# A change to a kernel

A Trainium2 kernel in raw Bass for eight cores. Each change is traced through the code before it is run; then its result is given, and at the end why.

## The inputs

From the reference program:

~~~python
kernel_name = 'mk_early_fusion_d4_tok_img1024_r4_436ead'
~~~

The reference program's inputs, by name, type and shape, before any split over the cores:

~~~text
x: float32 [4, 1, 512, 256]
txt: float32 [4, 32, 256]
L0_tok_W_qkv: float32 [256, 768]
L0_tok_b_qkv: float32 [768]
L0_tok_W_out: float32 [256, 256]
L0_tok_b_out: float32 [256]
L0_tok_ln_gamma: float32 [256]
L0_tok_ln_beta: float32 [256]
L0_attn_Wqkv: float32 [768, 256]
L0_attn_Wout: float32 [256, 256]
L0_attn_alpha: float32 [16, 8]
L0_attn_beta: float32 [16, 8]
L0_ffn_t_emb: float32 [4, 256]
L0_ffn_sw1: float32 [256, 512]
L0_ffn_sb1: float32 [512]
L0_ffn_sw3: float32 [256, 512]
L0_ffn_sb3: float32 [512]
L0_ffn_sw2: float32 [512, 256]
L0_ffn_sb2: float32 [256]
L0_ffn_w1: float32 [8, 256, 256]
L0_ffn_b1: float32 [8, 256]
L0_ffn_w2: float32 [8, 256, 256]
L0_ffn_b2: float32 [8, 256]
L1_attn_Wq: float32 [256, 256]
L1_attn_Wk: float32 [256, 256]
L1_attn_Wv: float32 [256, 256]
L1_attn_Wo: float32 [256, 256]
L1_ffn_enc_w: float32 [256, 512]
L1_ffn_enc_b: float32 [512]
L1_ffn_s2c_w: float32 [512, 64]
L1_ffn_s2c_b: float32 [64]
L1_ffn_r_w1: float32 [64, 64]
L1_ffn_r_b1: float32 [64]
L1_ffn_r_w2: float32 [64, 8]
L1_ffn_r_b2: float32 [8]
L1_ffn_e_w1: float32 [8, 64, 256]
L1_ffn_e_b1: float32 [8, 256]
L1_ffn_e_w2: float32 [8, 256, 64]
L1_ffn_e_b2: float32 [8, 64]
L1_ffn_c2s_w: float32 [64, 512]
L1_ffn_c2s_b: float32 [512]
L1_ffn_dec_w: float32 [512, 256]
L1_ffn_dec_b: float32 [256]
L1_ffn_ln_g: float32 [256]
L1_ffn_ln_b: float32 [256]
L2_attn_Wq: float32 [256, 1024]
L2_attn_Wk: float32 [256, 1024]
L2_attn_Wv: float32 [256, 1024]
L2_attn_Wr: float32 [1024, 256]
L2_ffn_ln1_g: float32 [256]
L2_ffn_ln1_b: float32 [256]
L2_ffn_Wqkv: float32 [256, 768]
L2_ffn_bqkv: float32 [768]
L2_ffn_Wo: float32 [256, 256]
L2_ffn_bo: float32 [256]
L2_ffn_ln2_g: float32 [256]
L2_ffn_ln2_b: float32 [256]
L2_ffn_gate_w: float32 [256, 8]
L2_ffn_W1: float32 [8, 256, 1024]
L2_ffn_b1: float32 [8, 1024]
L2_ffn_W2: float32 [8, 1024, 256]
L2_ffn_b2: float32 [8, 256]
L2_ffn_rW1: float32 [256, 1024]
L2_ffn_rb1: float32 [1024]
L2_ffn_rW2: float32 [1024, 256]
L2_ffn_rb2: float32 [256]
L2_ffn_coef_w: float32 [256, 2]
L2_ffn_coef_b: float32 [2]
L3_attn_ln_g: float32 [256]
L3_attn_ln_b: float32 [256]
L3_attn_w_qkv: float32 [768, 256]
L3_attn_b_qkv: float32 [768]
L3_attn_w_ent: float32 [1, 256]
L3_attn_b_ent: float32 [1]
L3_attn_w_out: float32 [256, 256]
L3_attn_b_out: float32 [256]
L3_ffn_w12: float32 [8, 1024, 256]
L3_ffn_w3: float32 [8, 256, 512]
L3_ffn_gate_w: float32 [8, 256]
~~~

## The kernel

This version passes the check below. Parts that the changes do not touch are left out, as marked.

~~~python
import concourse.bass as bass
from concourse import mybir
from collections import namedtuple
from contextlib import ExitStack, contextmanager
from itertools import takewhile
F32 = mybir.dt.float32
BF16 = mybir.dt.bfloat16
F32R = mybir.dt.float32r
ALU = mybir.AluOpType
ACT = mybir.ActivationFunctionType
AX = mybir.AxisListType
P = 128
# ... lines 13 to 15 left out
T = S_IMG + S_TXT
# ... lines 17 to 24 left out
E = 8
BANK = 512
VW = 32
PART_ROWS = 96
MAX_ROW = 96
MAX_PARTS = 2
RING = 6
# ... lines 32 to 61 left out
    at, out = 0, {}
# ... lines 63 to 91 left out
def stage(nc, env, label):
    block, new_sem = env["layer"]
    with ExitStack() as scope:
        def sb(name, shape, dt):
            return scope.enter_context(nc.sbuf_tensor(f"{label}_{name}", shape, dt))
# ... lines 97 to 106 left out
def layer_norm(nc, env, label, src, dst, n, eps, gamma=None, beta=None, add_to=None,
# ... lines 108 to 110 left out
    pieces = [(0, half), (half, n)]
    square, log, rstd, rstd2 = env["square"], env["log"], env["rstd"], env["rstd2"]
    with stage(nc, env, label) as (block, sb, sem):
# ... lines 114 to 137 left out
        def _(pe):
            def projection(i, mc):
                a, b = pieces[i]
# ... lines 141 to 143 left out
            def mean(i):
                a, b = pieces[i]
# ... lines 146 to 151 left out
            def variance(i):
                a, b = pieces[i]
# ... lines 154 to 185 left out
        def _(act):
            act.preload_act_table_set("natural_log_exp_and_others")
            for i, (a, b) in enumerate(pieces):
# ... lines 189 to 208 left out
        def _(dve):
            chain = Chain(dve, step)
            def add(i, mc):
                a, b = pieces[i]
# ... lines 213 to 225 left out
            for i, (a, b) in enumerate(pieces):
# ... lines 227 to 234 left out
            for i, (a, b) in enumerate(pieces):
# ... lines 236 to 262 left out
            if again and dst is not dst2:
                a, b = pieces[1]
# ... lines 265 to 267 left out
        if again and dst is not dst2:
            @block.gpsimd
            def _(pool):
                a, b = pieces[0]
# ... lines 272 to 289 left out
def attention_order(wide, poly, bias, heads, nch, nqch, parts, in_prob, in_smax):
# ... lines 291 to 293 left out
    def maxima(g, h):
        return [] if poly else [("smax", g, h + 1 - in_smax[t], t) for t in range(nqch) if (h + 1) % in_smax[t] == 0]
    def ahead(g):
        out = stacks(g, 0) + stacks(g, 1) + maxima(g, 0) + stacks(g, 2) + maxima(g, 1) + stacks(g, 3)
        return out + (maxima(g, 2) + [("mrow", g, 0)] + maxima(g, 3) if not poly else [])
    def sums(g, t, part):
        last = t == nch - 1 and part == parts[t] - 1
        return [("av", g, t, part)] + ([("ocopy", g)] if last else [])
# ... lines 302 to 306 left out
        before, due = None, []
# ... lines 308 to 331 left out
    else:
        sides = "kqb" if bias else "kq"
        steps += [("dense", side, 0) for side in sides]
        first = ahead(0)
        two = 2 * len(stacks(0, 0))
        steps += [("value", t, 0) for t in range(2)] + first[:two]
        steps += mixed(first[two:], [("value", t, 0) for t in range(2, nch)] +
                       ([] if bias else [("dense", side, 1) for side in sides]))
        deferred = [] if poly else [("mrow", 0, 2)]
        waiting, due, since, to_norm = [], [], 0, []
        for g in range(groups):
            probs = [("prob", g, t, h) for t in range(nch) for h in range(0, heads, in_prob[t])]
# ... lines 344 to 347 left out
            for s in main:
# ... lines 349 to 358 left out
                if t == 0 and h == 1:
                    steps += deferred
                    deferred = [] if poly else [("mrow", g + 1, 2)]
                since += 1
                if waiting and since >= 2 and (t < nch - 1 or g + 1 == groups or nqch > 4 and not poly):
# ... lines 364 to 366 left out
                if h + in_prob[t] == heads:
# ... lines 368 to 379 left out
def attention(nc, env, label, x, n, wqkv, out, causal=False, poly=False, bias=False, wide=False,
# ... lines 381 to 390 left out
    mrows = P if bias else PART_ROWS
# ... lines 392 to 394 left out
    toks, qtoks = windows(n), windows(m)
    nch, nqch = len(toks), len(qtoks)
    hard = causal and not wide
    kind16 = "own" if own else "soft" if wide else "hard"
# ... lines 399 to 408 left out
    def key_end(t):
        return min(P * (t + 1) * n // m, n) if hard else n
    def q_start(t):
        return P * t * m // n if hard else 0
    in_prob = [max(k for k in ((1, 2, 4) if hard else (1,)) if k == 1 or k * (m - q_start(t)) <= BANK)
               for t in range(nch)]
    in_smax = [2 if hard and 2 * key_end(t) <= BANK else 1 for t in range(nqch)]
    steps = attention_order(wide, poly, bias, heads, nch, nqch, [len(q_pieces(t)) for t in range(nch)],
                            in_prob, in_smax)
    block_uses = [heads // k for k in in_prob]
    def probs_of(block_no, h=0):
        g, t = divmod(block_no, nch)
        return g * sum(block_uses) + sum(block_uses[:t]) + -(-h // in_prob[t])
    def columns_of(step):
# ... lines 423 to 425 left out
        if kind == "smax":
            return in_smax[step[3]] * key_end(step[3])
        if kind == "prob":
            return in_prob[step[2]] * (m - q_start(step[2]))
        return {"value": BANK, "mrow": BANK * min(heads, 2), "norm": m, "project": 2 * KC * BANK}[kind]
    place, held_by, ring_at, fills = {}, [None] * RING, 0, [0] * RING
    for step in steps:
# ... lines 433 to 436 left out
        first = ring_at if ring_at + count <= RING else 0
        fills[first] += 1
        before = {held_by[k] for k in range(first, first + count)} - {None}
        place[step[-1]] = first, count, fills[first], sorted(before)
        held_by[first:first + count] = [step[-1]] * count
        ring_at = (first + count) % RING
    def pieces_of(use, a, b):
        first, count, _, _ = place[use]
        w = (b - a) // count
        return [(first + i, a + i * w, a + i * w + w) for i in range(count)]
    def over(use, lo, hi, total):
        first, count, _, _ = place[use]
        return ps[lo:hi, first:first + count, 0:total // count]
# ... lines 450 to 455 left out
    with stage(nc, env, label) as (block, sb, sem):
# ... lines 457 to 459 left out
        k_bufs = groups if paired else 2
        kst = [sb(f"kst{i}", [P, pairs if paired else heads, n], F32R) for i in range(k_bufs)]
        qst = [sb(f"qst{i}", [P, heads, m], F32R) for i in range(2)]
        kst2 = [sb(f"kst2_{i}", [P, heads, n], F32R) for i in range(2)] if wide else kst
        qst2 = [sb(f"qst2_{i}", [P, heads, m], F32R) for i in range(2)] if wide else qst
# ... lines 465 to 497 left out
        def q_by_act(g):
            return g == 0 and not wide and not poly
        def stack_of(h):
            return h // 2 if paired else h
# ... lines 502 to 511 left out
        def mask_parts(pieces, window, stretch):
            start, lo = window
            zero, first, end = (int(k * stretch) for k in (start, start + lo, start + P))
            return [(bank, a, max(a, first), min(b, end), zero) for bank, a, b in pieces if max(a, first) < min(b, end)]
# ... lines 516 to 529 left out
        def _(pe):
# ... lines 531 to 539 left out
            def from_tokens(step, pieces):
                side, use = step[1], step[-1]
                for bank, a, b in pieces:
# ... lines 543 to 547 left out
                    off = (first_key if side == "k" else 0) + ((step[2] * heads + step[3]) * hd if wide else step[2] * P)
                    for c in range(KC):
                        mm = pe.matmul(ps[:, bank, 0:b - a], wqkv[:, c, off:off + P], tokens_of(side, c, a, b),
                                       start=(c == 0), stop=(c == KC - 1))
                return mm
            of_tokens = [(step, pieces_of(step[-1], 0, across(step[1]))) for step in leading]
            for step, pieces in of_tokens:
                if step[1] == "b":
                    from_tokens(step, pieces).then_inc(ready(step[-1])[0], 1)
            for loaded in weights_loaded:
                pe.wait_ge(loaded.sem, loaded.whole)
            if x_ready:
                pe.wait_ge(x_ready.sem, x_ready.half)
            for step, pieces in of_tokens:
                if step[1] != "b" and len(pieces) == 2:
                    from_tokens(step, pieces[:1])
            if x_ready:
                pe.wait_ge(x_ready.sem, x_ready.whole)
            for step, pieces in of_tokens:
                if step[1] != "b":
                    from_tokens(step, pieces[-1:]).then_inc(ready(step[-1])[0], 1)
            first_av = next(k for k, step in enumerate(steps) if step[0] == "av")
            idled = False
            for no, step in enumerate(steps):
                kind, use = step[0], step[-1]
                if no < len(leading):
                    continue
                if kind not in UNPLACED:
                    for earlier in place[use][3]:
                        if no < first_av and not bias and kind_of[earlier][0] == "dense":
                            if x_ready and x_ready.banks and not idled:
                                pe.wait_ge(*x_ready.banks)
                            idled = True
                            keep_busy(pe, env, RING, 6 if nth[earlier] == KC else 3)
                        pe.wait_ge(last_reader[kind_of[earlier]], nth[earlier])
                if kind == "project":
                    project(range(step[1]))
                elif kind == "project_more":
                    project(range(step[1], groups - 1))
                elif kind == "dense":
                    from_tokens(step, pieces_of(use, 0, across(step[1]))).then_inc(ready(use)[0], 1)
                elif kind == "value":
                    _, t, w, _ = step
                    a = toks[t][0]
                    width = 512 if wide else D + (1 if gate else 0)
                    off = 2 * NH * HD2 + w * BANK if wide else 2 * D
                    for c in range(KC):
                        mm = pe.matmul(ps[:, place[use][0], 0:width], x[:, c, a:a + P],
                                       wqkv[:, c, off:off + width], start=(c == 0), stop=(c == KC - 1))
                    mm.then_inc(ready(use)[0], 1)
                elif kind == "stack":
                    _, side, g, h, _ = step
                    head = g * heads + h
                    if not wide and head % 8 == 0:
                        pe.wait_ge(low_ready[side], head // 8 + 1)
                        if bias and side == "q":
                            pe.wait_ge(low_ready["b"], head // 8 + 1)
                    if wide:
                        from_tokens(step, pieces_of(use, 0, across(side))).then_inc(ready(use)[0], 1)
                        continue
                    for bank, a, b in pieces_of(use, 0, across(side)):
                        chain = [(side, 0, high), (side, 1, low)]
                        if bias and side == "q":
                            chain += [("b", 0, high), ("b", 1, low)]
                        for j, (s, no, part) in enumerate(chain):
                            pick = env["pick_parts"]("p" if paired else s, no, head % 8)
                            mm = pe.matmul(ps[0:pick.shape[1], bank, 0:b - a], pick,
                                           part[s][:, head // 8, a:b], start=(j == 0), stop=(j == len(chain) - 1),
                                           skip_group_check=True)
                    mm.then_inc(ready(use)[0], 1)
                elif kind == "smax":
                    _, g, h0, t, _ = step
                    a = qtoks[t][0]
                    if t in (0, in_smax.index(1)):
                        h = h0 + in_smax[t] - 1
                        pe.wait_ge(*k_ready(g, h))
                        pe.wait_ge(q_stacked, g + 1 if wide else g * heads + h + 1)
                        if g < (1 if paired else 2) and h0 == 0:
                            if wide:
                                pe.wait_ge(fixes_loaded[g], 32)
# ... lines 628 to 637 stand in the diff
                                          start=True, stop=False, skip_group_check=True)
# ... lines 639 to 645 stand in the diff
                    _, g, h, _ = step
                    pe.wait_ge(mparts_ready, g * pairs + h // 2 + 1)
                    for i in range(min(heads, 2)):
                        out16 = ps[:, place[use][0] + i, :].bitcast(BF16)
                        for t, (a, lo) in enumerate(qtoks):
                            mm = pe.transpose(out16[MAX_ROW:MAX_ROW + MAX_PARTS, a + lo:a + P],
                                              mparts[g % 2][lo:P, t, h + i, :], c16("ident")[lo:P, lo:P])
                    mm.then_inc(ready(use)[0], 1)
                elif kind == "prob":
                    _, g, t, h0, _ = step
                    a = toks[t][0]
                    if t == 0:
                        if poly:
                            pe.wait_ge(*k_ready(g, h0))
                            pe.wait_ge(q_stacked, g * heads + h0 + 1)
                        else:
# ... lines 662 to 671 stand in the diff
                                          start=True, stop=False, skip_group_check=True)
# ... lines 673 to 679 stand in the diff
                    _, g, t, part = step
                    lo = toks[t][1]
                    block_no = g * nch + t
                    if part == 0:
                        if block_no == 0:
                            pe.wait_ge(values_ready if gate else values_read, nch * (2 if wide else 1))
                        pe.wait_ge(masked if poly else exps_ready, probs_of(block_no + 1))
                        earlier = g - (2 if cut == m else 1)
                        if t == 0 and earlier >= 0:
                            pe.wait_ge(sums_copied, earlier + 1)
                    start, stop = t == 0, t == nch - 1
                    i, u, v = q_pieces(t)[part]
                    o = u - (cut if i else 0)
                    for h in range(heads):
                        mm = pe.matmul(ps[sum_rows * h:sum_rows * h + sum_rows, sum_bank(g, i), o:o + v - u],
                                       value[lo:P, t, g * heads + h, :],
                                       prob[lo:P, (block_no % prob_bufs) * heads + h, u:v], start=start, stop=stop,
                                       skip_group_check=True)
                    if part == len(q_pieces(t)) - 1:
                        mm.then_inc(probs_used, 1)
                elif kind == "norm":
                    _, g, _ = step
                    pe.wait_ge(sums_copied, g + 1)
                    if wide:
                        pe.wait_ge(summed, (g + 1) * (nch - 1) * heads)
                    for bank, a, b in pieces_of(use, 0, m):
                        if wide:
                            for h in range(heads):
                                mm = pe.matmul(ps[HD2 * h:HD2 * h + HD2, bank, 0:b - a], c32("mean")[:, 0:HD2],
                                               ksum[:, g % 2, h, a:b], start=True, stop=True, skip_group_check=True)
                            continue
                        mm = pe.matmul(ps[:, bank, 0:b - a], c32("sum_rows"),
                                       osum[:, g % 2, a:b], start=True, stop=True)
                    mm.then_inc(ready(use)[0], 1)
        @block.scalar
        def _(act):
            for step in steps:
                kind, use = step[0], step[-1]
                if kind == "dense":
                    _, side, mc, _ = step
                    act.wait_ge(*ready(use))
                    b = vec({"q": bq, "k": bk, "b": "zero"}[side], mc)
                    act.activation(cut_up(use, high[side][:, mc, :]), over(use, 0, P, across(side)), ACT.Identity, bias=b)\
                        .then_inc(high_ready[side], 1)
                elif kind == "value" and values_by_act:
                    _, t, w, _ = step
                    lo = toks[t][1]
                    act.wait_ge(*ready(use))
                    if not wide:
                        act.wait_ge(set_up, 1)
                    per = BANK // HD2 if wide else NH
                    act.activation(value[lo:P, t, w * per:w * per + per, 0:hd],
                                   ps[lo:P, place[use][0], 0:per * hd].rearrange("p (h d) -> p h d", h=per), ACT.Copy)\
                        .then_inc(values_read, 1)
                elif kind == "value" and gate:
                    _, t, w, _ = step
                    lo = toks[t][1]
                    act.wait_ge(*ready(use))
                    act.activation(gates[lo:P, t:t + 1], ps[lo:P, place[use][0], D:D + 1], ACT.Sigmoid,
                                   bias=row(gate)[lo:P, :]).then_inc(gate_ready, 1)
                elif kind == "stack":
                    _, side, g, h, _ = step
                    if wide:
                        act.wait_ge(*ready(use))
                        b = g % 2
                        dst = kst if side == "k" else qst
                        for i in range(heads):
                            lo = HD2 * i
                            a = act.activation(cut_up(use, dst[b][lo:lo + HD2, i, :]), over(use, lo, lo + HD2, n),
                                               ACT.Copy)
                        a.then_inc(k_high if side == "k" else q_high, 1)
                    elif side == "q" and q_by_act(g):
                        rows = P if bias else PART_ROWS
                        act.wait_ge(*ready(use))
                        act.activation(cut_up(use, qst[0][0:rows, h, :]), over(use, 0, rows, m), ACT.Copy)\
                            .then_inc(q_stacked, 1)
                    elif side == "k":
                        act.wait_ge(*ready(use))
                        rows = HD2 if bias else PART_ROWS
                        act.activation(cut_up(use, kst[g % 2][0:rows, h, :]), over(use, 0, rows, n), ACT.Copy)\
                            .then_inc(k_stacked, 1)
                elif kind == "prob":
                    _, g, t, h, _ = step
                    lo = toks[t][1]
# ... lines 764 to 773 left out
                    func = ACT.Square if poly else ACT.Exp
                    args = {"scale": exp_scale}
                    if poly:
                        args = {"bias": vec("root_half")[lo:P], "scale": exp_scale * 0.5 ** 0.5}
                    a, b = q_start(t), m
                    k = in_prob[t]
# ... lines 780 to 802 left out
                elif kind == "mrow":
# ... lines 804 to 808 left out
                    act.activation(qst2[g % 2][MAX_ROW:MAX_ROW + MAX_PARTS, h:h + k, :],
                                   src[MAX_ROW:MAX_ROW + MAX_PARTS, :, 0:m], ACT.Copy).then_inc(mrows_ready, 1)
                elif kind == "norm":
# ... lines 812 to 815 left out
                    act.activation(cut_up(use, inv[:, :]), over(use, 0, P, m), ACT.Ln,
                                   bias=vec("eps6" if poly else "zero"), scale=float(D) * 2 ** 20 if wide else 1.0)\
# ... lines 818 to 822 left out
        def _(pool):
            chain = Chain(pool, pool_step)
            if wide:
                for i in range(2):
                    fix_k, fix_q = fixes
                    pool.dma_start(kst2[i][HD2:MAX_ROW + MAX_PARTS, :, :], fix_k).then_inc(fixes_loaded[i], 16)
                    pool.dma_start(qst2[i][HD2:MAX_ROW, :, :], fix_q).then_inc(fixes_loaded[i], 16)
# ... lines 830 to 840 left out
            for i in range(2):
# ... lines 842 to 845 left out
                elif not wide and not poly and i == 0:
# ... lines 847 to 850 left out
            for g in range(1, groups if paired else 0):
                if not poly:
# ... lines 853 to 864 left out
            for step in steps:
                kind = step[0]
                if kind == "prob" and wide and step[2]:
                    _, g, t, h, _ = step
                    lo = toks[t][1]
# ... lines 870 to 884 left out
        def _(dve):
# ... lines 886 to 891 left out
            for no, step in enumerate(steps):
# ... lines 893 to 904 left out
                elif kind == "value" and not values_by_act:
                    _, t, w, _ = step
                    lo = toks[t][1]
# ... lines 908 to 919 left out
                elif kind == "stack" and wide:
# ... lines 921 to 923 left out
                    for i in range(heads):
                        lo, other = HD2 * i, HD2 * (1 - i)
                        src = over(use, lo, lo + HD2, n)
                        if side == "k":
                            high_part, low_part = kst[b][lo:lo + HD2, i, :], kst2[b][0:HD2, i, :]
# ... lines 929 to 933 left out
                    for i in range(heads):
# ... lines 935 to 937 left out
                        else:
                            v = dve.tensor_copy(qst2[b][0:HD2, i, :], qst[b][lo:lo + HD2, i, :])
# ... lines 940 to 949 left out
                elif kind == "smax":
                    _, g, h, t, _ = step
                    lo = qtoks[t][1]
                    b = key_end(t)
                    dve.wait_ge(*ready(use))
                    k = in_smax[t]
# ... lines 956 to 968 left out
                elif kind == "prob" and poly:
                    _, g, t, h, _ = step
                    a, lo = toks[t]
                    block_no = g * nch + t
                    dve.wait_ge(exps_ready, probs_of(block_no, h + 1))
                    at, k = (block_no % prob_bufs) * heads + h, in_prob[t]
                    of_heads = prob[lo:P, at:at + k, :]
                    later, here = of_heads[:, :, a + P:n], of_heads[:, :, a + lo:a + P]
# ... lines 977 to 982 left out
def hash_ffn(nc, env, label, x, h, w, x_ready, loaded):
# ... lines 984 to 987 left out
    pieces = [(0, half), (half, n)]
# ... lines 989 to 997 left out
    with stage(nc, env, label) as (block, sb, sem):
# ... lines 999 to 1016 left out
        def _(pe):
            def gate_or_up(use, i):
                kind, k = steps[use]
                m = w["f0_sw1"] if kind == "a" else w["f0_sw3"]
                a, b = pieces[i]
# ... lines 1022 to 1030 left out
            for use, (kind, k) in enumerate(steps):
# ... lines 1032 to 1037 left out
                elif kind == "c":
                    pe.wait_ge(gated_ready, fc)
                    for i, (a, b) in enumerate(pieces):
# ... lines 1041 to 1155 left out
def moe(nc, env, label, x, xrows, route_x, route_rows, route_b, w1, w2, hidden_chunks, outw, func,
# ... lines 1157 to 1160 left out
    toks = chunks(n)
    nt, full = len(toks), n // P
# ... lines 1163 to 1184 left out
    with stage(nc, env, label) as (block, sb, sem):
        logits = sb("logits", [P, nt, E], F32)
        names = ("left", "chosen", "first", "key", "weight", "pick1")
        left, chosen, first, key, weight, pick1 = [sb(k, [P, nt, E], F32) for k in names]
# ... lines 1189 to 1238 left out
        def _(pe):
# ... lines 1240 to 1255 left out
            for use, (kind, e, f) in enumerate(steps):
# ... lines 1257 to 1259 left out
                if kind == "logit":
                    pe.wait_ge(inputs_loaded.sem, inputs_loaded.whole)
                    pe.wait_ge(x_ready.sem, x_ready.whole)
                    for t, (a, rows) in enumerate(toks):
# ... lines 1264 to 1267 left out
                elif kind == "turn":
                    keep_busy(pe, env, ni * s, 4)
                    pe.wait_ge(comb_ready, 1)
                    for t, (a, rows) in enumerate(toks):
# ... lines 1272 to 1356 left out
        def _(dve):
# ... lines 1358 to 1403 left out
            a, rows = toks[-1]
# ... lines 1405 to 1425 left out
            take_first(first[:, :, :])
            chain(dve.tensor_tensor(pick1[:, :, :], pick1[:, :, :], first[:, :, :], ALU.add))
# ... lines 1428 to 1445 left out
def top1_experts(nc, env, label, x, h, res, buffers, experts_up, experts_down, x_ready):
    ps, vec, c32, c16, row = env["ps"], env["vec"], env["c"], env["c16"], env["row"]
    w_route, w1, w2, table = buffers
    toks = chunks(T)
    nt = len(toks)
# ... lines 1451 to 1460 left out
    with stage(nc, env, label) as (block, sb, sem):
# ... lines 1462 to 1502 left out
        def x_banks(part):
            out = []
            for t in range(0, nt, 2):
                rows, k = toks[t][1], min(2, nt - t)
# ... lines 1507 to 1544 left out
        def _(pe):
# ... lines 1546 to 1554 left out
            for t, (a, rows) in enumerate(toks):
# ... lines 1556 to 1559 left out
            for t, (a, rows) in enumerate(toks):
# ... lines 1561 to 1568 left out
            for t in range(nt):
                for u in range(t + 1):
                    rows = toks[u][1]
# ... lines 1572 to 1574 left out
            for u in range(nt):
                rows = toks[u][1]
# ... lines 1577 to 1583 left out
            for t, (a, rows) in enumerate(toks):
# ... lines 1585 to 1605 left out
            for g in range(spans):
                pe.wait_ge(slots_ready, nt * (g + 1))
                for mc in range(KC):
# ... lines 1609 to 1611 left out
                    for t, (a, rows) in enumerate(toks):
# ... lines 1613 to 1617 left out
            def first(j):
# ... lines 1619 to 1654 left out
            for j in range(BLOCKS + 2):
                if j < BLOCKS:
                    first(j)
# ... lines 1658 to 1709 left out
        def _(dve):
# ... lines 1711 to 1720 left out
            tail = toks[-1][1]
# ... lines 1722 to 1767 left out
            for g in range(spans):
                if g >= 2:
                    dve.wait_ge(span_gathered, KC * (g - 1))
                for t, (a, rows) in enumerate(toks):
# ... lines 1772 to 1800 left out
def build(nc, a):
# ... lines 1802 to 1805 left out
    with ExitStack() as scope:
        def sb(name, shape, dt=F32):
            return scope.enter_context(nc.sbuf_tensor(name, shape, dt))
# ... lines 1809 to 1882 left out
        with layer(nc, env), ExitStack() as scope2:
            ready = layer_norm(nc, env, "ln_a1", h, xa, T, "eps5")
            project = small_attention("a1", xa, T, causal=True, poly=True, exp_scale=HD ** -0.5,
                                      prefetch=weights("a2"), x_ready=ready)
            def sb2(name, shape):
                return scope2.enter_context(nc.sbuf_tensor(name, shape, F32))
# ... lines 1889 to 1909 left out
        def expert_inputs(stack, label, width, n):
            route = stack.enter_context(nc.sbuf_tensor(f"{label}_route_sb", [P, KC, n], F32))
            first = stack.enter_context(nc.sbuf_tensor(f"{label}_w1_sb", [P, 2, KC, width], F32))
            sources = a[f"{label}_route"], a[f"{label}_w1"][0]
            return (route, first), [(dst, src.rearrange("(c p) n -> p c n", p=P))
                                    for dst, src in zip((route[:, :, :], first[:, 0, :, :]), sources)]
        with layer(nc, env):
# ... lines 1917 to 1930 left out
            with f2_scope:
                def sb3(name, shape):
                    return f2_scope.enter_context(nc.sbuf_tensor(name, shape, F32))
# ... lines 1934 to 2022 left out
    for at, part in TRIG_PARTS:
# ... lines 2024 to 2038 left out
        for at, part in order:
# ... lines 2040 to 2044 left out
        at, at2 = places_of(P, side), places_of(2 * P, side)
# ... lines 2046 to 2054 left out
        at, places = places_of(P, side), places_of(T, side)
# ... lines 2056 to 2127 left out
~~~

## The check

Each version is built for the chip and then run in the instruction-level simulator with its race detector on. The run must end, and the outputs must be finite and agree with the reference within bounds. A version can fail by a data race, a semaphore race, a deadlock, NaN or inf, wrong values, a read of memory that it has not written, or a refusal by the build. The simulator fills memory that was never written with NaN and refuses most reads of bytes that still belong to an earlier tile. The race detector takes semaphore waits and drains, with what follows from them, as order. Queue order serves between TensorE's matmuls and transposes, except in the row-tile case below; on another engine it does not order a compute instruction's write after an earlier compute instruction's read, whatever the distance. It also counts as data races, when nothing orders them, two engines on one PSUM bank and 32-partition quadrant, reads included; two matmuls from different row tiles of one tiling mode into one bank and quadrant; and two Pool instructions in which different Q7 cores both read or both write the same 16 partitions, the cores being counted from each operand's start partition. A wait on an engine's compute instruction covers its earlier compute instructions. Most reads of SBUF or PSUM bytes last written under another tensor's name are refused, padding included.

## Change 1, to the kernel above

~~~diff
--- before.py
+++ after.py
@@ -628,10 +628,10 @@
                             else:
                                 pe.wait_ge(set_up, g + 2)
                     last = key_end(t)
-                    for h in range(h0, h0 + in_smax[t]):
-                        at = 0 if in_smax[t] == 1 else (h - h0) * last
-                        pieces = pieces_of(use, 0, last)
-                        to_mask = mask_parts(pieces, qtoks[t], n / m) if hard else []
+                    pieces = pieces_of(use, 0, last)
+                    to_mask = mask_parts(pieces, qtoks[t], n / m) if hard else []
+                    of_heads = [(h, 0 if in_smax[t] == 1 else (h - h0) * last) for h in range(h0, h0 + in_smax[t])]
+                    for h, at in of_heads:
                         for bank, u, v in pieces:
                             if wide:
                                 pe.matmul(ps[:, bank, 0:v - u], qst[g % 2][:, h, a:a + P], kst[g % 2][:, h, u:v],
@@ -639,7 +639,8 @@
                             mm = pe.matmul(ps[:, bank, at:at + v - u], qst2[g % 2][0:mrows, h, a:a + P],
                                            kst2[g % k_bufs][0:mrows, stack_of(h), u:v], start=not wide,
                                            stop=not to_mask, skip_group_check=True)
-                        if to_mask:
+                    if to_mask:
+                        for h, at in of_heads:
                             mm = mask_into(pe, to_mask, mask_q, at)
                     mm.then_inc(ready(use)[0], 1)
                 elif kind == "mrow":
@@ -662,10 +663,11 @@
                             pe.wait_ge(mrows_ready, g * pairs + h0 // 2 + 1)
                     k = PART_ROWS if poly else krows
                     first = q_start(t)
-                    for h in range(h0, h0 + in_prob[t]):
-                        at = 0 if in_prob[t] == 1 else (h - h0) * (m - first)
-                        pieces = pieces_of(use, first, m)
-                        to_mask = mask_parts(pieces, toks[t], m / n) if (hard and not poly) or wide else []
+                    pieces = pieces_of(use, first, m)
+                    to_mask = mask_parts(pieces, toks[t], m / n) if (hard and not poly) or wide else []
+                    of_heads = [(h, 0 if in_prob[t] == 1 else (h - h0) * (m - first))
+                                for h in range(h0, h0 + in_prob[t])]
+                    for h, at in of_heads:
                         for bank, u, v in pieces:
                             if wide:
                                 pe.matmul(ps[:, bank, 0:v - u], kst[g % 2][:, h, a:a + P], qst[g % 2][:, h, u:v],
@@ -673,7 +675,8 @@
                             mm = pe.matmul(ps[:, bank, at:at + v - u], kst2[g % k_bufs][0:k, stack_of(h), a:a + P],
                                            qst2[g % 2][0:k, h, u:v], start=not wide, stop=not to_mask,
                                            skip_group_check=True)
-                        if to_mask:
+                    if to_mask:
+                        for h, at in of_heads:
                             mm = mask_into(pe, to_mask, mask_k, at)
                     mm.then_inc(ready(use)[0], 1)
                 elif kind == "av":
~~~

### Trace

1. Hunks in order.
   - Hunk 1 (`smax`): `pieces` and `to_mask` move out of the head loop. `of_heads` lists (h, at), with `at = 0` or `(h - h0) * last`. It touches the placed PSUM bank of `use`, `qst2` and `kst2`.
   - Hunk 2 (`smax`): `if to_mask` leaves the head loop, and a second loop runs `mask_into(pe, to_mask, mask_q, at)` after every head's score matmul.
   - Hunk 3 (`prob`): the same hoist, with `at = (h - h0) * (m - first)`.
   - Hunk 4 (`prob`): the same second loop with `mask_k`.
   - No semaphore, tile, shape or wait is altered.

2. Hoisting. `pieces_of(use, 0, last)`, `mask_parts(pieces, qtoks[t], n / m)` and the `prob` forms do not depend on h. Each call returns a fresh list and `mask_parts` has no visible side effect, so the values match those of the old loop. The names `of_heads`, `pieces` and `to_mask` are local Python names in the PE closure. The `of_heads` in the DVE function is a different local. Nothing fails here.

3. Is `mm` still the last matmul when `.then_inc(ready(use)[0], 1)` is attached? With masks, `mm` is the return of the last `mask_into`. Without masks it is the last score matmul. Matmuls start and complete in program order on TensorE, as the Trainium skill states on its TensorE page, so the increment still covers every write of the step. The count remains one per use. Semaphores and ordering therefore hold, and no wait was removed.

4. PSUM packing. `in_smax = [2 if hard and 2 * key_end(t) <= BANK else 1 ...]`. With m = n, as an example, `key_end(0) = min(128, n) = 128`, so 256 <= 512 gives 2. For t = 1, 2*256 = 512 <= 512 gives 2 again (n at least 256). For t = 2, 2*384 = 768 gives 1 when n is at least 384. Two heads then share one 2 KiB bank: for t = 0 head h0 occupies columns 0..127 and head h0+1 columns 128..255.
   For `prob`, `k * (m - q_start(t)) <= BANK` with k up to 4 when `hard`. The last key chunk has at most 128 queries left, so 4*128 = 512 fits and k = 4: four heads at columns 0, w, 2w, 3w of one bank. A middle chunk with 192 queries left would have k = 2, since 384 <= 512 and 768 does not fit. A first chunk with more than 256 queries has k = 1.

5. Written bits in the old order. Head h0 issued `start=not wide`, which is True for `hard`, then its mask matmul accumulated over its columns. Then head h0+1 issued its own start. That start cleared the bits of the whole bank, but head h0 had already finished adding, and its data stayed.

6. Does the new order keep that? For `smax` at t = 0:
   - score h0, start=True, columns 0..127: bits cleared over the bank, then set on 0..127, data S0.
   - score h0+1, start=True, columns 128..255: bits cleared over the whole bank, columns 0..127 included, then set on 128..255, data S1.
   - mask at = 0, columns 0..127: the bits are clear.
   - mask at = 128, columns 128..255: the bits are set, so it adds and gives S1 + mask.

   The Trainium skill's PSUM page says that a first matmul clears the bits over the whole 2 KiB bank on the quadrants it writes, and that a later one without that flag overwrites where the bit is clear. The third matmul thus replaces S0 by the bare mask. Both heads write all 128 output partitions (`a:a + P`), so no quadrant escapes.

7. Could `mask_into` use a start flag itself? Its body is left out. Its caller leaves the score group open with `stop=not to_mask`, and the mask must add to the score for the passing version to be right. A start there would have wiped the score before the change as well, so it accumulates.

8. Does the wrong `smax` reach the output? For head h0 the diagonal window's maximum is taken over mask values instead of scores. The maximum is a common shift for a query in the softmax, so alone it might cancel. The `prob` step decides.

9. `prob`, last chunk, k = 4 (four heads of a group): scores h0, h0+1, h0+2, h0+3 each start=True in the same bank. After the fourth, only columns 3w..4w-1 have bits set. The masks at 0, w and 2w overwrite the diagonal windows of three heads; the mask at 3w adds. The overwritten windows lose q·k and also the maximum rows that `qst2` and `kst2` contribute through `0:k`, so `ACT.Exp` sees only the mask. Allowed entries become exp(0) = 1, assuming the mask is 0 there, in place of exp(scale*(s - max)). Entries of the same query in other key chunks keep the right form, so the weights are mixed wrongly. With k = 2 one head of each pair suffers the same.

10. Which layers meet it? `(hard and not poly) or wide` guards `prob`. In `wide` attention `hard` is False, so `in_prob` and `in_smax` are 1: one head per use, each loop runs once, and the order is unchanged. The poly layer `a1` has no mask in `prob` and no `smax` step. The fault needs a causal, non-poly, non-wide layer. Those calls are left out, but the code carries `kind16 = ... "hard"` and packing that serve that case.

11. Might it fail earlier in another class? Every score matmul carries `skip_group_check=True`, so reopening the bank while another group is open is not refused on these lines; the flags of `mask_into` are unseen. All accesses stay on PE within the bank, with no race. No unwritten bytes are read, since every column holds a score or a mask. The mask is finite, and entries of 1 keep the sums positive, so NaN is unlikely. A too-small maximum could raise exponents, but overflow would need very large scores.

12. Forecast: the fault in steps 6 and 9 is certain on every schedule once a masked causal softmax layer packs two or more heads per bank. The output would be finite but should differ from the reference. The remaining doubt is the unseen layer list and head count.

Verdict before the run: it gives wrong values (chance of passing: 4 in 100).

### Result

The version produced NaN or inf.

~~~text
NonfiniteError: dt.float32@banks_set+512:[[4096, 128], [1, 272]]_acted has 3191 nonfinite elements, 9.165326286764707%
~~~

## Trying a fix

Steps 6, 8 and 9 found the cleared bits. The 3191 nonfinite of 128 by 272 elements at `banks_set+512`, `_acted`, are likely exponentials whose `smax` maximum was bare mask, the overflow step 11 doubted. Masks grouped after scores need one start per shared bank, in `smax` and `prob`.

~~~diff
--- before.py
+++ after.py
@@ -638,5 +638,5 @@
                                           start=True, stop=False, skip_group_check=True)
                             mm = pe.matmul(ps[:, bank, at:at + v - u], qst2[g % 2][0:mrows, h, a:a + P],
-                                           kst2[g % k_bufs][0:mrows, stack_of(h), u:v], start=not wide,
+                                            kst2[g % k_bufs][0:mrows, stack_of(h), u:v], start=not wide and h == h0,
                                            stop=not to_mask, skip_group_check=True)
                     if to_mask:
@@ -674,5 +674,5 @@
                                           start=True, stop=False, skip_group_check=True)
                             mm = pe.matmul(ps[:, bank, at:at + v - u], kst2[g % k_bufs][0:k, stack_of(h), a:a + P],
-                                           qst2[g % 2][0:k, h, u:v], start=not wide, stop=not to_mask,
+                                           qst2[g % 2][0:k, h, u:v], start=not wide and h == h0, stop=not to_mask,
                                            skip_group_check=True)
                     if to_mask:
~~~

The first head's start clears the bank's bits. Later heads find their disjoint columns clear and overwrite, so every score is set when its mask adds. Packed heads fit one bank and write all 128 partitions. Single-head and wide uses keep their flags. The poly layer's packed heads also lose their later starts, which the same rule makes harmless. The unseen flags of `mask_into` are the remaining small risk; counts and waits are unchanged. Chance of passing: 93 in 100.

The patched version passed the check.

The pass confirms the cleared bits as the fault and cures it: the bank is cleared once, the change's grouping of masks stays, and no order is added or given up. It does not show that `Exp` made the nonfinite elements, which the try calls likely, nor test the `smax` and `prob` hunks singly. The patched version was not run on a chip. The printed code shows no further place to mend.

## Why change 1 failed

The deciding rule is the one on the Trainium skill's PSUM page, measured on trn2: the start flag clears the written bits of the whole 2 KiB bank on the quadrants written, and a later matmul without it overwrites where the bit is clear. Before the change each head's mask was added before the next head's start. A chip would be harmed: wrong sums, no error.

The trace in hindsight. Steps 5 to 7 and 9 found the lost partial sum; the consequence was misread. Step 8 said a wrong maximum "is a common shift for a query in the softmax, so alone it might cancel". That holds only in exact arithmetic. Step 11 then set NaN or inf aside with "overflow would need very large scores", without testing how large the scores were, and step 12 called the output finite.

The printed code showed the risk. The maximum goes through `mrow` into rows of `qst2` for the next score matmul, and `ACT.Exp` follows with only `{"scale": exp_scale}`, so that maximum is the protection against overflow visible there. Step 6 already had the first window's S0 replaced wholly by the mask.

Step 9 followed the overwritten diagonal in `prob`, where exponentials of the bare mask are finite, and missed that an unpacked `prob` bank with intact score products can still overflow once `smax` is wrong. If the 272 columns of the message belong to one head, 2 × 272 = 544 exceeds 512, so that bank holds one head. Its sentence that entries in other key chunks "keep the right form" passed over the wrong maximum inside that form. How large the scores get is not printed, so inf was a live risk rather than a certainty.

To carry over. When matmul groups on disjoint columns of one PSUM bank and quadrant are interleaved, check that no start flag is issued there while a group already begun still has a matmul to add. If the lost sum feeds a softmax maximum, follow it into the exponential before calling the damage finite.
